# A change to a kernel

A Trainium2 kernel in raw Bass. Each change is traced through the code before it is run; then its result is given, and at the end why.

## The inputs

From the reference program:

~~~python
kernel_name = 'mk_cond_resid_d2_seqx_r8_54c99b'
~~~

The reference program's inputs, by name, type and shape:

~~~text
x: float32 [64, 32, 512]
itok_B_8_3872: int32 [64]
itok_B_2_6: int32 [64]
L0_cond_log_dt: float32 [32]
L0_cond_C: float32 [32, 64, 2]
L0_cond_log_A_real: float32 [32, 64]
L0_cond_A_imag: float32 [32, 64]
L0_cond_D: float32 [32]
L1_cond_W_gate: float32 [1376, 512]
L1_cond_W_up: float32 [1376, 512]
L1_cond_W_down: float32 [512, 1376]
L1_cond_A_gate: float32 [1, 16, 16, 512]
L1_cond_B_gate: float32 [1, 16, 1376, 16]
L1_cond_A_up: float32 [1, 16, 16, 512]
L1_cond_B_up: float32 [1, 16, 1376, 16]
L1_cond_A_down: float32 [1, 16, 16, 1376]
L1_cond_B_down: float32 [1, 16, 512, 16]
~~~

## The kernel

This version passes the check below. Parts that the changes do not touch are left out, as marked.

~~~python
from contextlib import ExitStack
import concourse.bass as bass
from concourse import mybir
F32 = mybir.dt.float32
F32R = mybir.dt.float32r
I32 = mybir.dt.int32
ALU = mybir.AluOpType
ACT = mybir.ActivationFunctionType
P = 128
NB, NH, NL = 64, 32, 512
KB = NL // P
NM = 64
NF = 1376
FB = -(-NF // P)
FLAST = NF - (FB - 1) * P
R = 16
BT = 4
NT = NB // BT
LR = BT * R
CH = [(0, 512), (512, 512), (1024, NF - 1024)]
NC = len(CH)
BLK = [(0, 4), (4, 4), (8, 3)]
WG = 2 * NF
BW = WG + NL
AW = KB * 2 * R + FB * R
DA_W = 288
DB_W = NL - DA_W
RS = 3
RC = 4
PAIRS = NH // 2
PA, PB = 32, 16
HG = 8
NG = NH // HG
LOG2E, LN2_HI = 1.4426950408889634, 0.693359375
LN2_LO = 0.6931471805599453 - LN2_HI
PI = 3.141592653589793
PI_HI = 3.140625
PI_LO = PI - PI_HI
MAGIC = 12582912.0
ABS_BITS = 0x7FFFFFFF
SCALE = 0.5
N_PRM = 6
def chunk_col(c, up):
    return 2 * CH[c][0] + up * CH[c][1]
def program(nc, xT, xr, wgu, wd, atab, btab, prm, lens, idx, out):
    top = ExitStack()
    with top:
        def sem(name):
            return top.enter_context(nc.semaphore(name))
        def sb(scope, name, shape, dt=F32):
            return scope.enter_context(nc.sbuf_tensor(name, shape, dt))
        kpad = nc.dram_tensor("kpad", (NH, P + NL), F32, kind="Internal")
# ... lines 53 to 66 left out
            small = sb(pk, "small", [P, 28, NH])
            prm_sb = sb(pk, "prm_sb", [P, N_PRM, NH])
            lvec = sb(pk, "lvec", [P, PA + PB])
# ... lines 70 to 78 left out
        with ExitStack() as pa:
            toep = sb(pa, "toep", [P, RC, 2, NL])
            um = sb(pa, "um", [P, RC, 2 * KB * NB])
            cv = sb(pa, "cv", [P, 2, 2 * KB * NB])
            len_i = sb(pa, "len_i", [P, NB], I32)
            len_f = sb(pa, "len_f", [P, NB])
            lcol = sb(pa, "lcol", [P, 2, KB])
            lmask = sb(pa, "lmask", [P, 2, KB, NB])
            stage = sb(pa, "stage", [P, RS, 2 * 512])
        b_raw.append(sb(top, "b_raw1", [LR, 2 * 512]))
# ... lines 89 to 97 left out
        t_hi = sb(top, "t_hi", [P, 2, P], F32R)
        t_lo = sb(top, "t_lo", [P, 2, P], F32R)
        td_m = sb(top, "td_m", [P, 2, LR])
        td_hi = sb(top, "td_hi", [P, P], F32R)
        td_lo = sb(top, "td_lo", [P, P], F32R)
        ht_hi = sb(top, "ht_hi", [P, FB, P], F32R)
        ht_lo = sb(top, "ht_lo", [P, FB, P], F32R)
        ps_g = [top.enter_context(nc.psum_tensor(f"ps_g{i}", [P, 512], F32)) for i in range(2)]
        ps_u = [top.enter_context(nc.psum_tensor(f"ps_u{i}", [P, 512], F32)) for i in range(2)]
        ps_da = top.enter_context(nc.psum_tensor("ps_da", [P, 512], F32))
        ps_db = top.enter_context(nc.psum_tensor("ps_db", [P, 512], F32))
        ps_x = [top.enter_context(nc.psum_tensor(f"ps_x{i}", [P, 512], F32)) for i in range(2)]
        ps_k = [ps_da, ps_db]
        ps_c = [ps_g[0], ps_g[1], ps_u[0], ps_u[1]]
        prm_in, len_in, idx_in = sem("prm_in"), sem("len_in"), sem("idx_in")
        x_in = [sem(f"x_in{g}") for g in range(NG)]
        stage_in = [sem(f"stage_in{i}") for i in range(RS)]
        stage_hi, stage_lo = sem("stage_hi"), sem("stage_lo")
        consts, ident_s, amask_ok, amask_ps, amaskt_ok = (sem("consts"), sem("ident_s"), sem("amask_ok"), sem("amask_ps"),
                                                 sem("amaskt_ok"))
        dar_ok = sem("dar_ok")
        steps = sem("steps")
        logmag, mag_done, trig_in, trig_done = sem("logmag"), sem("mag_done"), sem("trig_in"), sem("trig_done")
        ang_in, ang_out, tab_ready = sem("ang_in"), sem("ang_out"), sem("tab_ready")
        k_ps, k_ready, zero_out = sem("k_ps"), sem("k_ready"), sem("zero_out")
        k_out = [sem(f"k_out{g}") for g in range(NG)]
        toep_in = [sem(f"toep_in{i}") for i in range(RC)]
        um_in = [sem(f"um_in{i}") for i in range(RC)]
        um_ready, conv_ps, conv_sb, x1_pool = sem("um_ready"), sem("conv_ps"), sem("conv_sb"), sem("x1_pool")
        x1_dve = sem("x1_dve")
        a_in = sem("a_in")
        ag_ok = sem("ag_ok")
        b_in = [sem("b_in0"), sem("b_in1")]
        bd_in = sem("bd_in")
        b_hi, b_lo = sem("b_hi"), sem("b_lo")
        bd_hi, bd_lo = sem("bd_hi"), sem("bd_lo")
        ad_hi, ad_lo = sem("ad_hi"), sem("ad_lo")
        xt_ok, xhi_ok, xlo_ok = sem("xt_ok"), sem("xhi_ok"), sem("xlo_ok")
        a_ps, tm_ok, thi_ok, tlo_ok = sem("a_ps"), sem("tm_ok"), sem("thi_ok"), sem("tlo_ok")
        g_ps, u_ps, silu_ok, act_ok = sem("g_ps"), sem("u_ps"), sem("silu_ok"), sem("act_ok")
        ht_ps, hthi_ok, htlo_ok = sem("ht_ps"), sem("hthi_ok"), sem("htlo_ok")
        ad_ps = sem("ad_ps")
        res_ps, res_ok = sem("res_ps"), sem("res_ok")
# ... lines 141 to 143 left out
        def wait(eng, s, v):
            if not isinstance(v, int) or v > 0:
                eng.wait_ge(s, v)
        def tiles(eng, body):
            body(0, 0, True, False)
            with eng.Fori(0, NT // 2 - 1) as a:
                body(a, 1, False, False)
                body(a + 1, 0, False, False)
            body(NT // 2 - 1, 1, False, True)
        def chunk_uses(a, q, c):
            return NC * a + (NC * q + c) // 2
        pieces = []
        for c in range(NC):
            for kb in range(KB):
                cols = slice(chunk_col(c, 0), chunk_col(c, 0) + 2 * CH[c][1])
                pieces.append((wgu[kb * P:(kb + 1) * P, cols], w_hi[:, kb, cols], w_lo[:, kb, cols], P, (2 * CH[c][1],)))
        for f0 in range(0, FB - 1, 2):
            pieces.append((wd[f0 * P:(f0 + 2) * P, :].rearrange("(g p) n -> p g n", p=P),
                           wd_hi[:, f0:f0 + 2, 0:NL], wd_lo[:, f0:f0 + 2, 0:NL], P, (2, NL)))
        pieces.append((wd[(FB - 1) * P:NF, :], wd_hi[0:FLAST, FB - 1, 0:NL], wd_lo[0:FLAST, FB - 1, 0:NL], FLAST, (NL,)))
        NP_GU = KB * NC
        def staged(n):
            shape = pieces[n][4]
            size = shape[0] * (shape[1] if len(shape) > 1 else 1)
            v = stage[0:pieces[n][3], n % RS, 0:size]
            return v.rearrange("p (g n) -> p g n", g=2) if len(shape) > 1 else v
        DT, NAR, DAR, DAI = 8, 9, 10, 11
        block = top.enter_context(nc.Block())
        @block.sync
        def _(sp):
            def load_piece(n):
                wait(sp, stage_lo, n - RS + 1)
                sp.dma_start(staged(n), pieces[n][0]).then_inc(stage_in[n % RS], 16)
            def load_x(g):
                hs = slice(g * HG, (g + 1) * HG)
                w = HG * KB * NB
                sp.dma_start(x[:, hs, :, :].rearrange("p h k b -> p (h k b)"),
                             xT[:, g * w:(g + 1) * w]).then_inc(x_in[g], 16)
            def store_taps(g):
                sp.wait_ge(k_ready, g + 1)
                dst = bass.AP(tensor=kpad, offset=g * HG * (P + NL) + P, ap=[[PB, PA], [P + NL, HG], [1, PB]])
                sp.dma_start(dst, k_sb[:, g, :, :]).then_inc(k_out[g], 16)
            def load_toep(pair, slot, group, first):
                sp.wait_ge(k_out[group], 16)
                if not first:
                    sp.wait_ge(conv_ps, pair - RC + 1)
                src = bass.AP(tensor=kpad, offset=pair * (2 * (P + NL)) + 1, ap=[[1, P], [P + NL, 2], [1, NL]])
                sp.dma_start(toep[:, slot, :, :], src).then_inc(toep_in[slot], 16)
            def load_um(pair, slot, first):
                if not first:
                    sp.wait_ge(conv_ps, pair - RC + 1)
                sp.dma_start(um[:, slot, :], xr[bass.ds(pair * P, P), :]).then_inc(um_in[slot], 16)
            def indices(a, q):
                return [sp.value_load(idx_sb[0:1, bass.ds((2 * a + q) * BT + b, 1)], min_val=0, max_val=15)
                        for b in range(BT)]
            def load_a(a, q, ids):
                wait(sp, ag_ok, 2 * a + q)
                wait(sp, ad_lo, 2 * a + q)
                for b in range(BT):
                    src = atab[bass.ds(ids[b], 1), :, :].rearrange("a p n -> (a p) n")
                    sp.dma_start(a_raw[:, b, :], src).then_inc(a_in, 16)
            sp.dma_start(prm_sb[:, :, :], prm.rearrange("p (a h) -> p a h", a=N_PRM)).then_inc(prm_in, 16)
            load_piece(0)
            load_piece(1)
            sp.dma_start(len_i[:, :], lens.partition_broadcast(P)).then_inc(len_in, 16)
            sp.dma_start(idx_sb[0:1, :], idx.partition_broadcast(1)).then_inc(idx_in, 16)
            sp.wait_ge(consts, 1)
            sp.dma_start(kpad.ap()[:, 0:P], zeros[:, :]).then_inc(zero_out, 16)
            load_piece(2)
            for pair in range(RC):
                load_um(pair, pair, True)
            load_x(0)
            load_piece(3)
            load_x(1)
            load_piece(4)
            load_x(2)
            load_piece(5)
            load_piece(6)
            load_piece(7)
            sp.wait_ge(idx_in, 16)
            ids0 = indices(0, 0)
            store_taps(0)
            load_piece(8)
            sp.wait_ge(zero_out, 16)
            for pair in range(RC):
                load_toep(pair, pair, 0, True)
            store_taps(1)
            load_piece(9)
            for pair in range(RC, 2 * RC):
                load_toep(pair, pair % RC, 1, False)
                load_um(pair, pair % RC, False)
            store_taps(2)
            load_piece(10)
            for pair in range(2 * RC, PAIRS):
                load_toep(pair, pair % RC, pair // RC, False)
                load_um(pair, pair % RC, False)
                if pair == 2 * RC:
                    store_taps(3)
                if pair == 2 * RC + 2:
                    load_x(3)
            def load_b(a, q, c, ids):
                n = NC * (2 * a + q) + c
                wait(sp, b_lo, 2 * n - 2)
                slot, w = (NC * q + c) % 2, 2 * CH[c][1]
                for b in range(BT):
                    src = btab[bass.ds(ids[b], 1), :, chunk_col(c, 0):chunk_col(c, 0) + w].rearrange("a r n -> (a r) n")
                    sp.dma_start(b_raw[slot][b * R:(b + 1) * R, 0:w], src).then_inc(b_in[slot], 16)
            def load_bd(a, q, ids):
                wait(sp, bd_lo, 2 * a + q)
                for b in range(BT):
                    src = btab[bass.ds(ids[b], 1), :, WG:BW].rearrange("a r n -> (a r) n")
                    sp.dma_start(bd_raw[b * R:(b + 1) * R, :], src).then_inc(bd_in, 16)
            def store(a, q):
                t = 2 * a + q
                sp.wait_ge(y_ok, 2 * t + 2)
                sp.dma_start(out[bass.ds(t * P, P), :], y_sb[:, :]).then_inc(y_out, 16)
            load_a(0, 0, ids0)
            load_piece(11)
            load_b(0, 0, 0, ids0)
            load_piece(12)
            load_piece(13)
            sp.wait_ge(conv_ps, PAIRS - RC + 2)
            load_b(0, 0, 1, ids0)
            load_bd(0, 0, ids0)
            for n in range(14, len(pieces)):
                load_piece(n)
            def body(a, q, first, last):
                load_b(a, q, 2, indices(a, q))
                na, nq = (a, 1) if q == 0 else (a + 1, 0)
                if not last:
                    ids = indices(na, nq)
                    load_b(na, nq, 0, ids)
                if not first:
                    store(*((a, 0) if q == 1 else (a - 1, 1)))
                if not last:
                    load_a(na, nq, ids)
                    load_bd(na, nq, ids)
                    load_b(na, nq, 1, ids)
# ... lines 282 to 288 left out
        def _(pool):
            nc.gpsimd.memset(zeros[:, :], 0.0).then_inc(consts, 1)
            nc.gpsimd.iota(lvec[:, 0:PA], pattern=[[PB, PA]], base=0, channel_multiplier=0,
                           allow_small_or_imprecise_dtypes=True).then_inc(consts, 1)
            nc.gpsimd.iota(lvec[:, PA:PA + PB], pattern=[[1, PB]], base=0, channel_multiplier=0,
                           allow_small_or_imprecise_dtypes=True).then_inc(consts, 1)
            for i in range(2):
                nc.gpsimd.iota(lcol[:, i, :], pattern=[[P, KB]], base=(P - 1, 0)[i], channel_multiplier=(-1, 1)[i],
                               allow_small_or_imprecise_dtypes=True).then_inc(consts, 1)
            nc.gpsimd.memset(half_pi[:, :], PI / 2).then_inc(consts, 1)
            nc.gpsimd.memset(ident[:, :], 0.0).then_inc(ident_s, 1)
            pool.wait_ge(ident_s, 1)
# ... lines 301 to 314 left out
            def split_lo(n):
                pool.wait_ge(stage_hi, n + 1)
                nc.gpsimd.tensor_tensor(pieces[n][2], staged(n), pieces[n][1].bitcast(F32),
                                        ALU.subtract).then_inc(stage_lo, 1)
            def add_conv(pair):
                pool.wait_ge(conv_sb, pair + 1)
                v = x[:, 2 * pair:2 * pair + 2, :, :].rearrange("p h k b -> p (h k b)")
                nc.gpsimd.tensor_tensor(v, v, cv[:, pair % 2, :], ALU.add).then_inc(x1_pool, 1)
            split_lo(0)
            pool.wait_ge(consts, 6)
            pool.wait_ge(dar_ok, 1)
            for g in range(NG):
                shape = [P, HG, PA + PB]
                nc.gpsimd.tensor_tensor(gg[:, g], small[:, DAR, g * HG:(g + 1) * HG].unsqueeze(2).broadcast_to(shape),
                                        lvec[:, :].unsqueeze(1).broadcast_to(shape), ALU.mult).then_inc(logmag, 1)
            for n in range(1, 10):
                split_lo(n)
# ... lines 332 to 334 left out
            def pack_a(t):
                src = a_raw[:, :, 0:KB * 2 * R].rearrange("p b (k r) -> p k b r", r=R)
                nc.gpsimd.tensor_copy(a_gu[:, :, :, :], src).then_inc(ag_ok, 1)
            split_lo(10)
            pool.wait_ge(a_in, 16 * BT)
            pack_a(0)
            for n in range(11, len(pieces)):
                split_lo(n)
            def body(a, q, first, last):
                if not last:
                    t = 2 * a + q + 1
                    pool.wait_ge(res_ps, t)
                    pool.wait_ge(xlo_ok, t)
                    pool.wait_ge(a_ps, t)
                    pool.wait_ge(a_in, 16 * BT * (t + 1))
                    pool.wait_ge(x1_dve, PAIRS - RC)
                    nc.gpsimd.tensor_copy(xt[:, :, :].rearrange("p k (h b) -> p k h b", b=BT),
                                          x[:, :, :, bass.ds(t * BT, BT)].rearrange("p h k b -> p k h b")
                                          ).then_inc(xt_ok, 1)
                    pack_a(t)
            tiles(pool, body)
        @block.scalar
        def _(act):
            def split_hi(n):
                act.wait_ge(stage_in[n % RS], 16 * (n // RS + 1))
                nc.scalar.copy(pieces[n][1], staged(n)).then_inc(stage_hi, 1)
            def trig(g):
                s = g % 2
                act.wait_ge(trig_in, g + 1)
                if g >= 2:
                    act.wait_ge(k_ps, g - 1)
                nc.scalar.activation(e1[0:NM, s, :, :], ab[0:NM, s, :, :], ACT.Sin, bias=half_pi[0:NM, :],
                                     scale=-1.0).then_inc(trig_done, 1)
                nc.scalar.activation(e1[NM:P, s, :, :], rr[NM:P, s, :, :], ACT.Sin).then_inc(trig_done, 1)
                nc.scalar.activation(e2[0:NM, s, :, :], rr[0:NM, s, :, 0:PA], ACT.Sin).then_inc(trig_done, 1)
                nc.scalar.activation(e2[NM:P, s, :, :], ab[NM:P, s, :, 0:PA], ACT.Sin, bias=half_pi[NM:P, :],
                                     scale=-1.0).then_inc(trig_done, 1)
            split_hi(0)
            split_hi(1)
            split_hi(2)
            act.wait_ge(consts, 6)
            act.wait_ge(logmag, NG)
            nc.scalar.activation(gg[:, :, :, :], gg[:, :, :, :], ACT.Exp).then_inc(mag_done, 1)
            act.wait_ge(ang_in, 1)
            nc.scalar.activation(small[:, 16, :], small[:, 14, :], ACT.Sin).then_inc(ang_out, 1)
            nc.scalar.activation(small[:, 17, :], small[:, 15, :], ACT.Sin, bias=half_pi[:, :],
                                 scale=-1.0).then_inc(ang_out, 1)
            first_piece = [3, 8, 9, 9, NP_GU]
            for g in range(NG):
                trig(g)
                for n in range(first_piece[g], first_piece[g + 1]):
                    split_hi(n)
            act.wait_ge(k_ready, NG)
            for g in range(NG):
                act.wait_ge(k_out[g], 16)
            def x_hi_part(a, q, first):
                t = 2 * a + q
                act.wait_ge(xt_ok, t + 1)
                if first:
                    act.wait_ge(conv_ps, PAIRS)
                else:
                    wait(act, u_ps, NC * (t - 1))
                nc.scalar.copy(x_hi[:, q, :, :], xt[:, :, :]).then_inc(xhi_ok, 1)
            def b_hi_part(a, q, c, up):
                n = NC * (2 * a + q) + c
                slot, w = (NC * q + c) % 2, CH[c][1]
                if up == 0:
                    act.wait_ge(b_in[slot], 16 * BT * (chunk_uses(a, q, c) + 1))
                wait(act, u_ps if up else g_ps, n)
                nc.scalar.copy(b_spl[0:LR, up, 0:w], b_raw[slot][:, up * w:(up + 1) * w]).then_inc(b_hi, 1)
            def body(a, q, first, last):
                t = 2 * a + q
                na, nq = (a, 1) if q == 0 else (a + 1, 0)
                act.wait_ge(tm_ok, t + 1)
                wait(act, u_ps, NC * t)
                for up in range(2):
                    src = t_m[up * LR:(up + 1) * LR, :, :].rearrange("p h b -> p (h b)")
                    nc.scalar.copy(t_hi[0:LR, up, :], src).then_inc(thi_ok, 1)
                    nc.scalar.copy(t_hi[LR:P, up, :], src).then_inc(thi_ok, 1)
                if not first:
                    td_hi_part(t - 1)
                def silu(c):
                    n = NC * t + c
                    act.wait_ge(g_ps, n + 1)
                    wait(act, ht_ps, n - 1)
                    s, w = (NC * q + c) % 2, CH[c][1]
                    nc.scalar.activation(h_act[:, s, 0:w], ps_g[s][:, 0:w], ACT.Silu).then_inc(silu_ok, 1)
                def ht_hi_part(c):
                    act.wait_ge(ht_ps, NC * t + c + 1)
                    if c == 0 and first:
                        act.wait_ge(stage_lo, len(pieces))
                    elif c == 0:
                        act.wait_ge(down_ps, t)
                    evacuate(c)
                def evacuate(c):
                    f0, nf = BLK[c]
                    bank = [0, 1, 1][c]
                    if c < NC - 1:
                        nc.scalar.copy(ht_hi[:, f0:f0 + nf, :],
                                       ps_x[bank][:, 0:nf * P].rearrange("p (f t) -> p f t", t=P)).then_inc(hthi_ok, 1)
                    else:
                        nc.scalar.copy(ht_hi[:, f0:f0 + nf - 1, :],
                                       ps_x[bank][:, 0:(nf - 1) * P].rearrange("p (f t) -> p f t", t=P)).then_inc(hthi_ok, 1)
                        nc.scalar.copy(ht_hi[0:FLAST, f0 + nf - 1, :],
                                       ps_x[bank][0:FLAST, (nf - 1) * P:nf * P]).then_inc(hthi_ok, 1)
# ... lines 440 to 451 left out
                nc.scalar.copy(bd_spl[0:LR, :], bd_raw[:, :]).then_inc(bd_hi, 1)
                if first:
                    split_hi(16)
                    split_hi(17)
# ... lines 456 to 459 left out
                silu(2)
                if not last:
                    b_hi_part(na, nq, 0, 0)
                    b_hi_part(na, nq, 0, 1)
                ht_hi_part(1)
                act.wait_ge(res_ps, t + 1)
                wait(act, y_out, 16 * t)
                nc.scalar.copy(y_sb[:, :], ps_x[0][:, :]).then_inc(res_ok, 1)
                if not last:
                    x_hi_part(na, nq, False)
                ht_hi_part(2)
            def td_hi_part(t):
                act.wait_ge(td_ps, t + 1)
                wait(act, y_ps, t)
                nc.scalar.copy(td_hi[:, :], ps_x[1][:, 0:P]).then_inc(tdhi_ok, 1)
            x_hi_part(0, 0, True)
            b_hi_part(0, 0, 0, 0)
            b_hi_part(0, 0, 0, 1)
            split_hi(12)
            split_hi(13)
            tiles(act, body)
            td_hi_part(NT - 1)
        @block.vector
        def _(dve):
            count = [0]
            def step(ins, now=True):
                count[0] += 1
                ins.then_inc(steps, 1)
                if now:
                    dve.wait_ge(steps, count[0])
            def sm(i, n=1):
                return small[:, i:i + n, :]
            V = nc.vector
            def exp_parts(src, at, n):
                q_, s_, r_, k_ = sm(at, n), sm(at + n, n), sm(at + 2 * n, n), sm(at + 3 * n, n)
                step(V.tensor_scalar(r_, src, 88.0, -87.0, ALU.min, ALU.max))
                step(V.tensor_scalar(s_, r_, LOG2E, MAGIC + 127.0, ALU.mult, ALU.add))
                step(V.tensor_scalar(k_, s_, MAGIC + 127.0, None, ALU.subtract))
                step(V.tensor_scalar(s_.bitcast(I32), s_.bitcast(I32), 23, None, ALU.logical_shift_left))
                step(V.scalar_tensor_tensor(out=r_, in0=k_, scalar=-LN2_HI, in1=r_, op0=ALU.mult, op1=ALU.add))
                step(V.scalar_tensor_tensor(out=r_, in0=k_, scalar=-LN2_LO, in1=r_, op0=ALU.mult, op1=ALU.add))
                step(V.tensor_scalar(q_, r_, 1 / 5040, None, ALU.mult))
                for c in (1 / 720, 1 / 120, 1 / 24, 1 / 6, 1 / 2, 1.0):
                    step(V.scalar_tensor_tensor(out=q_, in0=q_, scalar=c, in1=r_, op0=ALU.add, op1=ALU.mult))
                return q_, s_
            def stt(o, i, i0, s, i1, op0, op1):
                step(V.scalar_tensor_tensor(out=sm(o), in0=sm(i0), scalar=s, in1=i1, op0=op0, op1=op1))
            step(V.memset(sgn[0:NM, :], 1.0), False)
            step(V.memset(sgn[NM:P, :], -1.0), False)
            prm_ = lambda i, n=1: prm_sb[:, i:i + n, :]
            dve.wait_ge(prm_in, 16)
            q_, s_ = exp_parts(prm_(0, 2), 0, 2)
            step(V.scalar_tensor_tensor(out=sm(8, 2), in0=q_, scalar=1.0, in1=s_, op0=ALU.add, op1=ALU.mult))
            V.scalar_tensor_tensor(out=sm(DAR), in0=sm(NAR), scalar=-1.0, in1=sm(DT), op0=ALU.mult,
                                   op1=ALU.mult).then_inc(dar_ok, 1)
            step(V.tensor_tensor(sm(DAI), prm_(2), sm(DT), ALU.mult))
            dve.wait_ge(consts, 6)
            step(V.tensor_scalar(sm(12), sm(DAI), 0.5, None, ALU.mult))
            step(V.tensor_scalar(sm(13), sm(12), 1 / PI, MAGIC, ALU.mult, ALU.add))
            step(V.tensor_scalar(sm(13), sm(13), MAGIC, None, ALU.subtract))
            step(V.scalar_tensor_tensor(out=sm(14), in0=sm(13), scalar=-PI_HI, in1=sm(12), op0=ALU.mult, op1=ALU.add))
            step(V.scalar_tensor_tensor(out=sm(14), in0=sm(13), scalar=-PI_LO, in1=sm(14), op0=ALU.mult, op1=ALU.add))
            V.tensor_scalar(sm(15).bitcast(I32), sm(14).bitcast(I32), ABS_BITS, None, ALU.bitwise_and).then_inc(ang_in, 1)
            def phases(g):
                s = g % 2
                hs = slice(g * HG, (g + 1) * HG)
                shape = [P, HG, PA + PB]
                lv = lvec[:, :].unsqueeze(1).broadcast_to(shape)
                dai = small[:, DAI, hs].unsqueeze(2).broadcast_to(shape)
                t_, r_, a_ = th[:, s], rr[:, s], ab[:, s]
                step(V.tensor_tensor(r_, dai, lv, ALU.mult))
                step(V.tensor_scalar(t_, r_, 1 / PI, MAGIC, ALU.mult, ALU.add))
                step(V.tensor_scalar(a_, t_, MAGIC, None, ALU.subtract))
                step(V.scalar_tensor_tensor(out=r_, in0=a_, scalar=-PI_HI, in1=r_, op0=ALU.mult, op1=ALU.add))
                step(V.scalar_tensor_tensor(out=r_, in0=a_, scalar=-PI_LO, in1=r_, op0=ALU.mult, op1=ALU.add))
                V.tensor_scalar(a_.bitcast(I32), r_.bitcast(I32), ABS_BITS, None, ALU.bitwise_and).then_inc(trig_in, 1)
            phases(0)
            dve.wait_ge(dar_ok, 1)
            q_, s_ = exp_parts(sm(DAR), 0, 1)
            step(V.tensor_tensor(sm(4), q_, s_, ALU.mult))
            step(V.scalar_tensor_tensor(out=sm(4), in0=s_, scalar=-1.0, in1=sm(4), op0=ALU.add, op1=ALU.add))
            dve.wait_ge(ang_out, 2)
            SI, CO, EM = 16, 17, 4
            step(V.tensor_tensor(sm(19), sm(SI), sm(SI), ALU.mult))
            step(V.tensor_scalar(sm(20), sm(19), -2.0, 1.0, ALU.mult, ALU.add))
            step(V.tensor_tensor(sm(20), sm(20), sm(EM), ALU.mult))
            step(V.scalar_tensor_tensor(out=sm(20), in0=sm(19), scalar=-2.0, in1=sm(20), op0=ALU.mult, op1=ALU.add))
            step(V.tensor_tensor(sm(21), sm(SI), sm(CO), ALU.mult))
            step(V.tensor_scalar(sm(21), sm(21), 2.0, None, ALU.mult))
            step(V.scalar_tensor_tensor(out=sm(21), in0=sm(EM), scalar=1.0, in1=sm(21), op0=ALU.add, op1=ALU.mult))
            XR, YI = 20, 21
            step(V.tensor_tensor(sm(22), sm(NAR), sm(NAR), ALU.mult), False)
            step(V.tensor_tensor(sm(23), prm_(2), prm_(2), ALU.mult))
            step(V.tensor_tensor(sm(22), sm(22), sm(23), ALU.add))
            step(V.reciprocal(sm(22), sm(22)))
            step(V.tensor_tensor(sm(23), sm(YI), prm_(2), ALU.mult), False)
            step(V.tensor_tensor(sm(24), sm(XR), sm(NAR), ALU.mult))
            step(V.tensor_tensor(sm(23), sm(23), sm(24), ALU.subtract))
            step(V.tensor_tensor(sm(23), sm(23), sm(22), ALU.mult), False)
            step(V.tensor_tensor(sm(24), sm(XR), prm_(2), ALU.mult), False)
            step(V.tensor_tensor(sm(25), sm(YI), sm(NAR), ALU.mult))
            step(V.scalar_tensor_tensor(out=sm(24), in0=sm(24), scalar=-1.0, in1=sm(25), op0=ALU.mult, op1=ALU.subtract))
            step(V.tensor_tensor(sm(24), sm(24), sm(22), ALU.mult))
            step(V.tensor_tensor(sm(25), prm_(3), sm(23), ALU.mult), False)
            step(V.tensor_tensor(sm(26), prm_(4), sm(24), ALU.mult))
            step(V.tensor_tensor(sm(25), sm(25), sm(26), ALU.subtract))
            step(V.tensor_tensor(sm(26), prm_(3), sm(24), ALU.mult), False)
            step(V.tensor_tensor(sm(27), prm_(4), sm(23), ALU.mult))
            step(V.tensor_tensor(sm(26), sm(26), sm(27), ALU.add))
            step(V.tensor_scalar(sm(25), sm(25), sgn[:, :], 2.0, ALU.mult, ALU.mult))
            step(V.tensor_scalar(sm(26), sm(26), -2.0, None, ALU.mult))
            def taps(g):
                dve.wait_ge(k_ps, g + 1)
                step(V.tensor_copy(k_sb[:, g, :, :], ps_k[g % 2][0:PA, 0:HG * PB].rearrange("a (h b) -> a h b", b=PB)))
                V.tensor_tensor(k_sb[0:1, g, :, 0], k_sb[0:1, g, :, 0], prm_sb[0:1, 5, g * HG:(g + 1) * HG],
                                ALU.add).then_inc(k_ready, 1)
            def tables(g):
                s = g % 2
                hs = slice(g * HG, (g + 1) * HG)
                t_, g_, c1, c2 = th[:, s], gg[:, g], e1[:, s], e2[:, s]
                pr = small[:, 25, hs].unsqueeze(2).broadcast_to([P, HG, PA])
                pi_ = small[:, 26, hs].unsqueeze(2).broadcast_to([P, HG, PA])
                step(V.scalar_tensor_tensor(out=g_.bitcast(I32), in0=t_.bitcast(I32), scalar=31, in1=g_.bitcast(I32),
                                            op0=ALU.logical_shift_left, op1=ALU.bitwise_xor))
                dve.wait_ge(trig_done, 4 * g + 4)
                w_ = ab[:, s, :, 0:PA]
                step(V.tensor_tensor(w_, c1[:, :, 0:PA], pr, ALU.mult), False)
                step(V.tensor_tensor(c2, c2, pi_, ALU.mult))
                step(V.tensor_tensor(c2, c2, w_, ALU.add))
                V.tensor_tensor(c2, c2, g_[:, :, 0:PA], ALU.mult).then_inc(tab_ready, 1)
                V.tensor_tensor(c1[:, :, PA:], c1[:, :, PA:], g_[:, :, PA:], ALU.mult).then_inc(tab_ready, 1)
            def two(v):
                return v.rearrange("p (h n) -> p h n", h=2)
            def mask_input(pair, slot):
                dve.wait_ge(um_in[slot], 4 * (pair - slot) + 16)
                V.tensor_tensor(two(um[:, slot, :]), two(um[:, slot, :]), mask_in, ALU.mult).then_inc(um_ready, 1)
            def mask_output(pair, slot):
                dve.wait_ge(conv_ps, pair + 1)
                V.tensor_tensor(two(cv[:, slot % 2, :]), two(ps_c[slot][:, :]), mask_out, ALU.mult).then_inc(conv_sb, 1)
            def add_conv(pair, slot):
                v = x[:, bass.ds(2 * pair, 2), :, :].rearrange("p h k b -> p (h k b)")
                dve.wait_ge(conv_sb, pair + 1)
                V.tensor_tensor(v, v, cv[:, slot % 2, :], ALU.add).then_inc(x1_dve, 1)
            dve.wait_ge(mag_done, 1)
            tables(0)
            dve.wait_ge(len_in, 16)
            step(V.tensor_copy(len_f[:, :], len_i[:, :]))
            for i in range(2):
                for kb in range(KB):
                    step(V.tensor_scalar(lmask[:, i, kb, :], len_f[:, :], lcol[:, i, kb:kb + 1], None, ALU.is_gt), False)
            dve.wait_ge(steps, count[0])
            mask_in, mask_out = (lmask[:, i, :, :].rearrange("p k b -> p (k b)").unsqueeze(1).broadcast_to([P, 2, KB * NB])
                                 for i in range(2))
            taps(0)
            phases(1)
            mask_input(0, 0)
            mask_input(1, 1)
            phases(2)
            tables(1)
            mask_input(2, 2)
            mask_input(3, 3)
            taps(1)
            phases(3)
            tables(2)
            mask_output(0, 0)
            mask_input(4, 0)
            taps(2)
            tables(3)
            mask_input(5, 1)
            mask_output(1, 1)
            taps(3)
            for pair in (2, 3):
                dve.wait_ge(x1_pool, pair - 1)
                mask_output(pair, pair)
            mask_input(6, 2)
            dve.wait_ge(x1_pool, RC)
            for g in range(1, NG - 1):
# ... lines 637 to 652 left out
            V.tensor_copy(amask_t[:, :], ps_x[0][:, 0:LR]).then_inc(amaskt_ok, 1)
            def x_lo_part(a, q, first):
                t = 2 * a + q
                dve.wait_ge(xhi_ok, t + 1)
                V.tensor_tensor(x_lo[:, q, :, :], xt[:, :, :], x_hi[:, q, :, :].bitcast(F32),
                                ALU.subtract).then_inc(xlo_ok, 1)
            def b_lo_part(a, q, c, up):
                n = NC * (2 * a + q) + c
                slot, w = (NC * q + c) % 2, CH[c][1]
                dve.wait_ge(b_hi, 2 * n + up + 1)
                V.tensor_tensor(b_spl[LR:P, up, 0:w], b_raw[slot][:, up * w:(up + 1) * w],
                                b_spl[0:LR, up, 0:w].bitcast(F32), ALU.subtract).then_inc(b_lo, 1)
            def td_lo_part(t):
                dve.wait_ge(tdhi_ok, t + 1)
                V.tensor_tensor(td_lo[:, :], ps_x[1][:, 0:P], td_hi[:, :].bitcast(F32), ALU.subtract).then_inc(tdlo_ok, 1)
            def finish(t):
                dve.wait_ge(y_ps, t + 1)
                dve.wait_ge(res_ok, t + 1)
                V.tensor_tensor(y_sb[:, 0:DA_W], y_sb[:, 0:DA_W], ps_da[:, 0:DA_W], ALU.add).then_inc(y_ok, 1)
                V.tensor_tensor(y_sb[:, DA_W:NL], y_sb[:, DA_W:NL], ps_db[:, 0:DB_W], ALU.add).then_inc(y_ok, 1)
            def body(a, q, first, last):
                t = 2 * a + q
                na, nq = (a, 1) if q == 0 else (a + 1, 0)
# ... lines 676 to 680 left out
                for up in range(2):
                    rows = slice(up * LR, (up + 1) * LR)
                    src = t_m[rows, :, :].rearrange("p h b -> p (h b)")
                    for half in range(2):
                        V.tensor_tensor(t_lo[half * LR:(half + 1) * LR, up, :], src, t_hi[rows, up, :].bitcast(F32),
                                        ALU.subtract).then_inc(tlo_ok, 1)
                if not first:
                    td_lo_part(t - 1)
                def gated(c):
                    n = NC * t + c
                    s, w = (NC * q + c) % 2, CH[c][1]
                    dve.wait_ge(silu_ok, n + 1)
                    dve.wait_ge(u_ps, n + 1)
                    V.tensor_tensor(h_act[:, s, 0:w], h_act[:, s, 0:w], ps_u[s][:, 0:w], ALU.mult).then_inc(act_ok, 1)
                def ht_lo_part(c):
                    f0, nf = BLK[c]
                    bank = [0, 1, 1][c]
                    dve.wait_ge(hthi_ok, (NC + 1) * t + c + 1 + (c == NC - 1))
                    full = nf if c < NC - 1 else nf - 1
                    V.tensor_tensor(ht_lo[:, f0:f0 + full, :],
                                    ps_x[bank][:, 0:full * P].rearrange("p (f t) -> p f t", t=P),
                                    ht_hi[:, f0:f0 + full, :].bitcast(F32), ALU.subtract).then_inc(htlo_ok, 1)
                    if full < nf:
                        V.tensor_tensor(ht_lo[0:FLAST, f0 + full, :], ps_x[bank][0:FLAST, full * P:nf * P],
                                        ht_hi[0:FLAST, f0 + full, :].bitcast(F32), ALU.subtract).then_inc(htlo_ok, 1)
                dve.wait_ge(ad_hi, t + 1)
                ad = a_raw[:, :, KB * 2 * R:AW].rearrange("p b (f r) -> p f b r", r=R)
                cols = lambda w: w[:, :, NL:NL + LR].rearrange("p f (b r) -> p f b r", r=R)
                V.tensor_tensor(cols(wd_lo), ad, cols(wd_hi).bitcast(F32), ALU.subtract).then_inc(ad_lo, 1)
                b_lo_part(a, q, 1, 0)
                gated(0)
# ... lines 712 to 715 left out
                V.tensor_tensor(bd_spl[LR:P, :], bd_raw[:, :], bd_spl[0:LR, :].bitcast(F32),
                                ALU.subtract).then_inc(bd_lo, 1)
                b_lo_part(a, q, 2, 0)
                gated(1)
# ... lines 720 to 743 left out
        def _(pe):
            T = nc.tensor
            def taps(g):
                s = g % 2
                pe.wait_ge(tab_ready, 2 * g + 2)
                if g >= 2:
                    pe.wait_ge(k_ready, g - 1)
                for h in range(HG):
                    last = T.matmul(ps_k[s][0:PA, h * PB:(h + 1) * PB], e2[:, s, h, :], e1[:, s, h, PA:PA + PB],
                                    start=True, stop=True)
                last.then_inc(k_ps, 1)
            def conv(pair, slot, first):
                pe.wait_ge(toep_in[slot], 4 * (pair - slot) + 16)
                pe.wait_ge(um_ready, pair + 1)
                if not first:
                    pe.wait_ge(conv_sb, pair - RC + 1)
                for h in range(2):
                    at = h * KB * NB
                    for d in range(KB):
                        n = (KB - d) * NB
                        last = T.matmul(ps_c[slot][:, at + d * NB:at + KB * NB], toep[:, slot, h, d * P:(d + 1) * P],
                                        um[:, slot, at:at + n], start=(d == 0), stop=(d == KB - 1))
                last.then_inc(conv_ps, 1)
# ... lines 767 to 782 left out
            T.transpose(ps_x[0][:, 0:LR], amask[0:LR, :, :].rearrange("p h b -> p (h b)"),
                        ident[0:LR, 0:LR]).then_inc(amask_ps, 1)
            def body(a, q, first, last):
                t = 2 * a + q
                pe.wait_ge(ag_ok, t + 1)
# ... lines 788 to 791 left out
                for kb in range(KB):
                    w = a_gu[:, 2 * kb:2 * kb + 2, :, :].rearrange("p g b r -> p (g b r)")
                    ins = T.matmul(ps_x[0][:, 0:P], w, xt[:, kb, :], start=(kb == 0), stop=(kb == KB - 1))
                ins.then_inc(a_ps, 1)
                def base(c, up):
                    n = NC * t + c
# ... lines 798 to 810 left out
                def lora(c, up):
                    n = NC * t + c
                    s, w = (NC * q + c) % 2, CH[c][1]
                    ps = (ps_u if up else ps_g)[s]
                    if c == 0 and not up:
                        pe.wait_ge(tlo_ok, 4 * t + 4)
                    pe.wait_ge(b_lo, 2 * n + up + 1)
                    T.matmul(ps[:, 0:w], t_hi[:, up, :], b_spl[:, up, 0:w], start=False, stop=False)
                    T.matmul(ps[:, 0:w], t_lo[:, up, :], b_spl[:, up, 0:w], start=False,
                             stop=True).then_inc(u_ps if up else g_ps, 1)
                def transpose_act(c):
                    f0, nf = BLK[c]
# ... lines 823 to 831 left out
                    for f in range(nf):
                        rows = P if f0 + f < FB - 1 else FLAST
                        ins = T.transpose(ps_x[bank][0:rows, f * P:(f + 1) * P], h_act[:, s, f * P:f * P + rows],
                                          ident[:, :])
                    ins.then_inc(ht_ps, 1)
                def down(f, bank):
                    rows = P if f < FB - 1 else FLAST
                    ps, c0, c1 = ((ps_da, 0, DA_W), (ps_db, DA_W, NL + LR))[bank]
                    for hs, ws in ((ht_hi, wd_hi), (ht_hi, wd_lo), (ht_lo, wd_hi)):
                        ins = T.matmul(ps[:, 0:c1 - c0], hs[0:rows, f, :], ws[0:rows, f, c0:c1],
                                       start=(f == 0 and hs is ht_hi and ws is wd_hi),
                                       stop=(bank == 1 and f == FB - 1 and hs is ht_lo))
                    return ins
                def down_chunk(c):
                    for f in range(BLK[c][0], BLK[c][0] + BLK[c][1]):
                        for bank in range(2):
                            down(f, bank)
# ... lines 849 to 865 left out
                for kb in range(KB):
                    ins = T.transpose(ps_x[0][:, kb * P:(kb + 1) * P], xt[:, kb, :], ident[:, :])
                ins.then_inc(res_ps, 1)
                wait(pe, y_ok, 2 * t)
                if first:
# ... lines 871 to 877 left out
                for f in range(BLK[2][0], FB):
                    ins = down(f, 1)
                ins.then_inc(ad_ps, 1)
                for f in range(BLK[2][0], FB):
                    ins = down(f, 0)
                ins.then_inc(down_ps, 1)
            def transpose_td(t):
                pe.wait_ge(td_ok, t + 1)
                pe.wait_ge(htlo_ok, (NC + 1) * (t + 1))
                T.transpose(ps_x[1][:, 0:P], td_m[:, :, :].rearrange("p a r -> p (a r)"), ident[:, :]).then_inc(td_ps, 1)
            def down_lora(t):
                pe.wait_ge(tdlo_ok, t + 1)
                pe.wait_ge(bd_lo, t + 1)
                for ts, end in ((td_hi, False), (td_lo, True)):
                    T.matmul(ps_da[:, 0:DA_W], ts[:, :], bd_spl[:, 0:DA_W], start=False, stop=end)
                    ins = T.matmul(ps_db[:, 0:DB_W], ts[:, :], bd_spl[:, DA_W:NL], start=False, stop=end,
                                   skip_group_check=True)
                ins.then_inc(y_ps, 1)
            tiles(pe, body)
            transpose_td(NT - 1)
            down_lora(NT - 1)
def kernel(x, itok_B_8_3872, itok_B_2_6, L0_cond_log_dt, L0_cond_C, L0_cond_log_A_real, L0_cond_A_imag, L0_cond_D,
# ... lines 900 to 906 left out
    def interleave(g, u):
        return np.concatenate([m[..., s:s + w] for s, w in CH for m in (g, u)], axis=-1)
# ... lines 909 to 921 left out
    C = np.asarray(L0_cond_C)
# ... lines 923 to 931 left out
    ins = [nc.dram_tensor(k, v.shape, mybir.dt.from_np(v.dtype), kind="ExternalInput").ap() for k, v in arrays.items()]
    out = nc.dram_tensor("out", (NT * P, NL), F32, kind="ExternalOutput").ap()
# ... lines 934 to 938 left out
~~~

## The check

Each version is built for the chip and then run in the instruction-level simulator with its race detector on. The run must end, and the outputs must be finite and agree with the reference within bounds. A version can fail by a data race, a semaphore race, a deadlock, NaN or inf, wrong values, a read of memory that it has not written, or a refusal by the build. The simulator fills memory that was never written with NaN and refuses most reads of bytes that still belong to an earlier tile.

## Change 1, to the kernel above

~~~diff
--- before.py
+++ after.py
@@ -116,6 +116,7 @@
         consts, ident_s, amask_ok, amask_ps, amaskt_ok = (sem("consts"), sem("ident_s"), sem("amask_ok"), sem("amask_ps"),
                                                  sem("amaskt_ok"))
         dar_ok = sem("dar_ok")
+        phase_done, mask_done = sem("phase_done"), sem("mask_done")
         steps = sem("steps")
         logmag, mag_done, trig_in, trig_done = sem("logmag"), sem("mag_done"), sem("trig_in"), sem("trig_done")
         ang_in, ang_out, tab_ready = sem("ang_in"), sem("ang_out"), sem("tab_ready")
@@ -223,17 +224,17 @@
             sp.wait_ge(idx_in, 16)
             ids0 = indices(0, 0)
             store_taps(0)
-            load_piece(8)
             sp.wait_ge(zero_out, 16)
             for pair in range(RC):
                 load_toep(pair, pair, 0, True)
+                if pair % 2:
+                    load_piece(8 + pair // 2)
             store_taps(1)
-            load_piece(9)
+            load_piece(10)
             for pair in range(RC, 2 * RC):
                 load_toep(pair, pair % RC, 1, False)
                 load_um(pair, pair % RC, False)
             store_taps(2)
-            load_piece(10)
             for pair in range(2 * RC, PAIRS):
                 load_toep(pair, pair % RC, pair // RC, False)
                 load_um(pair, pair % RC, False)
@@ -379,7 +380,7 @@
             nc.scalar.activation(small[:, 16, :], small[:, 14, :], ACT.Sin).then_inc(ang_out, 1)
             nc.scalar.activation(small[:, 17, :], small[:, 15, :], ACT.Sin, bias=half_pi[:, :],
                                  scale=-1.0).then_inc(ang_out, 1)
-            first_piece = [3, 8, 9, 9, NP_GU]
+            first_piece = [3, 8, 8, 10, NP_GU]
             for g in range(NG):
                 trig(g)
                 for n in range(first_piece[g], first_piece[g + 1]):
@@ -482,25 +483,31 @@
         @block.vector
         def _(dve):
             count = [0]
-            def step(ins, now=True):
+            def chain(ins, now, beside=None, i=0):
                 count[0] += 1
                 ins.then_inc(steps, 1)
+                if beside is not None:
+                    beside(i)
                 if now:
                     dve.wait_ge(steps, count[0])
+            def step(ins, now=True):
+                chain(ins, now)
             def sm(i, n=1):
                 return small[:, i:i + n, :]
             V = nc.vector
-            def exp_parts(src, at, n):
+            def exp_parts(src, at, n, beside=None):
+                def step(ins, i):
+                    chain(ins, True, beside, i)
                 q_, s_, r_, k_ = sm(at, n), sm(at + n, n), sm(at + 2 * n, n), sm(at + 3 * n, n)
-                step(V.tensor_scalar(r_, src, 88.0, -87.0, ALU.min, ALU.max))
-                step(V.tensor_scalar(s_, r_, LOG2E, MAGIC + 127.0, ALU.mult, ALU.add))
-                step(V.tensor_scalar(k_, s_, MAGIC + 127.0, None, ALU.subtract))
-                step(V.tensor_scalar(s_.bitcast(I32), s_.bitcast(I32), 23, None, ALU.logical_shift_left))
-                step(V.scalar_tensor_tensor(out=r_, in0=k_, scalar=-LN2_HI, in1=r_, op0=ALU.mult, op1=ALU.add))
-                step(V.scalar_tensor_tensor(out=r_, in0=k_, scalar=-LN2_LO, in1=r_, op0=ALU.mult, op1=ALU.add))
-                step(V.tensor_scalar(q_, r_, 1 / 5040, None, ALU.mult))
-                for c in (1 / 720, 1 / 120, 1 / 24, 1 / 6, 1 / 2, 1.0):
-                    step(V.scalar_tensor_tensor(out=q_, in0=q_, scalar=c, in1=r_, op0=ALU.add, op1=ALU.mult))
+                step(V.tensor_scalar(r_, src, 88.0, -87.0, ALU.min, ALU.max), 0)
+                step(V.tensor_scalar(s_, r_, LOG2E, MAGIC + 127.0, ALU.mult, ALU.add), 1)
+                step(V.tensor_scalar(k_, s_, MAGIC + 127.0, None, ALU.subtract), 2)
+                step(V.tensor_scalar(s_.bitcast(I32), s_.bitcast(I32), 23, None, ALU.logical_shift_left), 3)
+                step(V.scalar_tensor_tensor(out=r_, in0=k_, scalar=-LN2_HI, in1=r_, op0=ALU.mult, op1=ALU.add), 4)
+                step(V.scalar_tensor_tensor(out=r_, in0=k_, scalar=-LN2_LO, in1=r_, op0=ALU.mult, op1=ALU.add), 5)
+                step(V.tensor_scalar(q_, r_, 1 / 5040, None, ALU.mult), 6)
+                for i, c in enumerate((1 / 720, 1 / 120, 1 / 24, 1 / 6, 1 / 2, 1.0), 7):
+                    step(V.scalar_tensor_tensor(out=q_, in0=q_, scalar=c, in1=r_, op0=ALU.add, op1=ALU.mult), 7)
                 return q_, s_
             def stt(o, i, i0, s, i1, op0, op1):
                 step(V.scalar_tensor_tensor(out=sm(o), in0=sm(i0), scalar=s, in1=i1, op0=op0, op1=op1))
@@ -514,28 +521,52 @@
                                    op1=ALU.mult).then_inc(dar_ok, 1)
             step(V.tensor_tensor(sm(DAI), prm_(2), sm(DT), ALU.mult))
             dve.wait_ge(consts, 6)
-            step(V.tensor_scalar(sm(12), sm(DAI), 0.5, None, ALU.mult))
-            step(V.tensor_scalar(sm(13), sm(12), 1 / PI, MAGIC, ALU.mult, ALU.add))
-            step(V.tensor_scalar(sm(13), sm(13), MAGIC, None, ALU.subtract))
-            step(V.scalar_tensor_tensor(out=sm(14), in0=sm(13), scalar=-PI_HI, in1=sm(12), op0=ALU.mult, op1=ALU.add))
-            step(V.scalar_tensor_tensor(out=sm(14), in0=sm(13), scalar=-PI_LO, in1=sm(14), op0=ALU.mult, op1=ALU.add))
-            V.tensor_scalar(sm(15).bitcast(I32), sm(14).bitcast(I32), ABS_BITS, None, ALU.bitwise_and).then_inc(ang_in, 1)
-            def phases(g):
+            def phase_step(g, i):
                 s = g % 2
                 hs = slice(g * HG, (g + 1) * HG)
                 shape = [P, HG, PA + PB]
-                lv = lvec[:, :].unsqueeze(1).broadcast_to(shape)
-                dai = small[:, DAI, hs].unsqueeze(2).broadcast_to(shape)
                 t_, r_, a_ = th[:, s], rr[:, s], ab[:, s]
-                step(V.tensor_tensor(r_, dai, lv, ALU.mult))
-                step(V.tensor_scalar(t_, r_, 1 / PI, MAGIC, ALU.mult, ALU.add))
-                step(V.tensor_scalar(a_, t_, MAGIC, None, ALU.subtract))
-                step(V.scalar_tensor_tensor(out=r_, in0=a_, scalar=-PI_HI, in1=r_, op0=ALU.mult, op1=ALU.add))
-                step(V.scalar_tensor_tensor(out=r_, in0=a_, scalar=-PI_LO, in1=r_, op0=ALU.mult, op1=ALU.add))
-                V.tensor_scalar(a_.bitcast(I32), r_.bitcast(I32), ABS_BITS, None, ALU.bitwise_and).then_inc(trig_in, 1)
-            phases(0)
+                if i > 0:
+                    dve.wait_ge(phase_done, 5 * g + i)
+                if i == 0:
+                    ins = V.tensor_tensor(r_, small[:, DAI, hs].unsqueeze(2).broadcast_to(shape),
+                                          lvec[:, :].unsqueeze(1).broadcast_to(shape), ALU.mult)
+                elif i == 1:
+                    ins = V.tensor_scalar(t_, r_, 1 / PI, MAGIC, ALU.mult, ALU.add)
+                elif i == 2:
+                    ins = V.tensor_scalar(a_, t_, MAGIC, None, ALU.subtract)
+                elif i == 3:
+                    ins = V.scalar_tensor_tensor(out=r_, in0=a_, scalar=-PI_HI, in1=r_, op0=ALU.mult, op1=ALU.add)
+                elif i == 4:
+                    ins = V.scalar_tensor_tensor(out=r_, in0=a_, scalar=-PI_LO, in1=r_, op0=ALU.mult, op1=ALU.add)
+                else:
+                    ins = V.tensor_scalar(a_.bitcast(I32), r_.bitcast(I32), ABS_BITS, None, ALU.bitwise_and)
+                ins.then_inc(phase_done if i < 5 else trig_in, 1)
+            def phases(g, first=0):
+                for i in range(first, 6):
+                    phase_step(g, i)
+            def length_mask_step(i):
+                if i == 0:
+                    dve.wait_ge(len_in, 16)
+                    V.tensor_copy(len_f[:, :], len_i[:, :]).then_inc(mask_done, 1)
+                elif i <= 2 * KB:
+                    if i == 1:
+                        dve.wait_ge(mask_done, 1)
+                    side, kb = divmod(i - 1, KB)
+                    V.tensor_scalar(lmask[:, side, kb, :], len_f[:, :], lcol[:, side, kb:kb + 1], None,
+                                    ALU.is_gt).then_inc(mask_done, 1)
+            beside = lambda i: phase_step(0, i)
+            chain(V.tensor_scalar(sm(12), sm(DAI), 0.5, None, ALU.mult), True, beside, 0)
+            chain(V.tensor_scalar(sm(13), sm(12), 1 / PI, MAGIC, ALU.mult, ALU.add), True, beside, 1)
+            chain(V.tensor_scalar(sm(13), sm(13), MAGIC, None, ALU.subtract), True, beside, 2)
+            chain(V.scalar_tensor_tensor(out=sm(14), in0=sm(13), scalar=-PI_HI, in1=sm(12), op0=ALU.mult, op1=ALU.add),
+                  True, beside, 3)
+            chain(V.scalar_tensor_tensor(out=sm(14), in0=sm(13), scalar=-PI_LO, in1=sm(14), op0=ALU.mult, op1=ALU.add),
+                  True, beside, 4)
+            V.tensor_scalar(sm(15).bitcast(I32), sm(14).bitcast(I32), ABS_BITS, None, ALU.bitwise_and).then_inc(ang_in, 1)
+            phase_step(0, 5)
             dve.wait_ge(dar_ok, 1)
-            q_, s_ = exp_parts(sm(DAR), 0, 1)
+            q_, s_ = exp_parts(sm(DAR), 0, 1, length_mask_step)
             step(V.tensor_tensor(sm(4), q_, s_, ALU.mult))
             step(V.scalar_tensor_tensor(out=sm(4), in0=s_, scalar=-1.0, in1=sm(4), op0=ALU.add, op1=ALU.add))
             dve.wait_ge(ang_out, 2)
@@ -602,16 +633,11 @@
                 V.tensor_tensor(v, v, cv[:, slot % 2, :], ALU.add).then_inc(x1_dve, 1)
             dve.wait_ge(mag_done, 1)
             tables(0)
-            dve.wait_ge(len_in, 16)
-            step(V.tensor_copy(len_f[:, :], len_i[:, :]))
-            for i in range(2):
-                for kb in range(KB):
-                    step(V.tensor_scalar(lmask[:, i, kb, :], len_f[:, :], lcol[:, i, kb:kb + 1], None, ALU.is_gt), False)
-            dve.wait_ge(steps, count[0])
             mask_in, mask_out = (lmask[:, i, :, :].rearrange("p k b -> p (k b)").unsqueeze(1).broadcast_to([P, 2, KB * NB])
                                  for i in range(2))
             taps(0)
             phases(1)
+            dve.wait_ge(mask_done, 2 * KB + 1)
             mask_input(0, 0)
             mask_input(1, 1)
             phases(2)
~~~

### Trace

1. Hunks in order.
- Two new semaphores, `phase_done` and `mask_done`.
- SP queue: pieces 8 and 9 move into the loop of the toep loads of group 0, and piece 10 moves ahead of the group 1 loads. This touches `stage` slots, `stage_in` and `stage_lo`.
- ACT: `first_piece` becomes `[3, 8, 8, 10, NP_GU]`.
- DVE: `step` becomes a wrapper over `chain`, which can issue a side instruction before its wait. `exp_parts` takes `beside`.
- DVE: `phases` is cut into `phase_step`, counted on `phase_done`. Phase 0 runs beside the `sm(12..15)` chain.
- DVE: the length masks move into `length_mask_step`, run beside the second `exp_parts`. They write `len_f` and `lmask` and increment `mask_done`.
- DVE: the old mask block and its two waits go, and `dve.wait_ge(mask_done, 2 * KB + 1)` comes before `mask_input(0, 0)`.

2. Can the new piece order stall? `load_piece(n)` waits for `stage_lo` at n-2: 6 for piece 8, 7 for piece 9 and 8 for piece 10. ACT casts pieces 0 to 2, then 3 to 7 after `trig(0)`, so Pool's `split_lo` brings `stage_lo` to 8 without needing piece 8. None of the three loads waits on a later load. Closed.

3. Does ACT then block? The ranges are 3..7 after trig(0), none after trig(1), 8 and 9 after trig(2), and 10 and 11 (`NP_GU` = 4*3 = 12) after trig(3). trig(2) needs `trig_in` 3 and `k_ps` 1. `trig_in` 3 comes from `phases(2)`, which follows `mask_input(1, 1)`, and that needs only um pair 1, loaded early. Piece 10 is loaded after `store_taps(1)`, which needs `k_ready` 2. That follows DVE `taps(1)`, tables(1) and trig(1), all ahead of split 10. Piece 11 loads after the pair loop, which needs `conv_ps` up to 12. Pool leaves its `range(1, 10)` loop after piece 9 and goes on to left-out lines before `split_lo(10)`. trig(3) comes before both casts, so the tables are not held by them. No cycle shows in printed lines.

4. Phase counts: `phase_step(g, i)` for i in 0..4 increments `phase_done`, and i = 5 increments `trig_in`. For g = 0, step 1 waits 1 and step 5 waits 5. For g = 1, step 1 waits 6 = 5*1+1 after five earlier increments plus that of step 0. For g = 3, the last wait is 20, the total. Every increment is on the Vector engine, and each dependent step waits for its predecessor. Closed.

5. Phase 0 inputs: `small[:, DAI]` is produced by a `step` that waits, and `lvec` is covered by `dve.wait_ge(consts, 6)`. The side writes go to `th`, `rr` and `ab`, while the main chain writes `sm(12..14)`. The final `sm(15)` instruction reads `sm(14)` after chain 4 has waited. Closed by that wait.

6. The first `exp_parts` call has `beside=None`, so `chain` skips the side call. The inner `step(ins, i)` shadows the outer one only in that function, so the signatures match.

7. Second `exp_parts` with `length_mask_step`: which indices reach it? The first seven calls pass 0 to 6. The loop is `for i, c in enumerate((...), 7)`, so i runs 7 to 12, but the call ends `ALU.mult), 7)`. The index passed is the literal 7 on all six trips.

8. What do those indices write? KB = 512/128 = 4, so masks need i = 1..8 with `divmod(i - 1, 4)`:
- i = 0 copies `len_f`.
- i = 1..4 write `lmask[:, 0, 0..3]`.
- i = 5 and 6 write `lmask[:, 1, 0]` and `lmask[:, 1, 1]`.
- i = 7 gives divmod(6, 4) = (1, 2), so `lmask[:, 1, 2]` is written six times.
- i = 8, which would be (1, 3), never comes.

So `lmask[:, 1, 3, :]` has no writer. The only other writer, the old double loop, is removed by the diff.

9. Does the gate stop it? `mask_done` gets 1 + 6 + 6 = 13 increments, and the wait asks for 9. It passes after the third write of `[1, 2]`, so there is no hang, and the missing block stays hidden.

10. Are the six writes of `lmask[:, 1, 2]` a race? Between two of them stands one chain instruction and a wait on `steps` for the chain instruction before the earlier write, so no semaphore directly orders neighbouring writes. They are on one engine, with identical bytes. The Trainium skill says the next Vector op does not start until the pipe empties when held, and warns that same-engine read-after-write is unsafe. It does not state a hazard for write-after-write. A report here is possible, not certain. The later read in `mask_output` comes after many `steps` waits on the same engine.

11. Who reads the missing block? `mask_out` is `lmask[:, 1, :, :]` flattened to 256 columns and broadcast over two heads. `mask_output(0, 0)` multiplies `ps_c[0]` by it into `cv[:, 0, :]`, so columns 192..255 of each head take the unwritten operand. The input masks (`side` 0) are all complete, so `mask_input` is clean.

12. What value is there? Never-written SBUF holds NaN in the simulator, and NaN times a finite sum is NaN. Unless a read is refused first, Pool's `add_conv(0)` puts it in `x` for kb = 3. `xt` takes x for every kb, and unless a read is refused first, matmuls and residual transposes carry it to `out`. Lines 53 to 66 are left out, so whether `pa` reuses bytes of an earlier scope cannot be read. If it did and they had been written, the simulator could refuse the read instead.

13. Are the other mask operands ready? `lcol` is covered by consts 6, `len_i` by `len_in` 16 and `len_f` by `mask_done` 1. Closed.

14. Weighing: the certain fault, on every schedule, is the literal 7 that leaves `lmask[:, 1, 3, :]` unwritten while the gate at 9 passes. It is met first at `mask_output(0, 0)`. The repeated writes in step 10 are a lesser possibility, as is a report of it as an unwritten read. The forecast is NaN.

Verdict before the run: it produces NaN or inf (chance of passing: 3 in 100).

### Result

The version failed with a data race.

~~~text
RaceCondition: Single-core race (core 0)
WRITE(lmask) without proper synchronization with prior op WRITE(lmask) which is DVE instruction #46, but this WRITE is only synchronized with DVE instructions through #45.
Prior Instruction I-1635 : DVE TensorScalarPtr out=[dt.float32@lmask_set+384:[[512, 128], [1, 64]]] in=[dt.float32@len_f_set:[[64, 128], [1, 64]], dt.float32@lcol_set+6:[[8, 128], [1, 1]]] op0=AluOpType.is_gt reverse0=False op1=AluOpType.bypass reverse1=False apply_transpose=False is_tensor_scalar_addr=False is_scalar_tensor_tensor=False is_tensor_tensor_scan=False negate_second_output=False  update:S[mask_done]++1
Current Instruction I-1638 : DVE TensorScalarPtr out=[dt.float32@lmask_set+384:[[512, 128], [1, 64]]] in=[dt.float32@len_f_set:[[64, 128], [1, 64]], dt.float32@lcol_set+6:[[8, 128], [1, 1]]] op0=AluOpType.is_gt reverse0=False op1=AluOpType.bypass reverse1=False apply_transpose=False is_tensor_scalar_addr=False is_scalar_tensor_tensor=False is_tensor_tensor_scan=False negate_second_output=False  update:S[mask_done]++1
~~~

## Trying a fix

Steps 7, 8 and 10 found it: the literal 7 sends every `enumerate` trip to `divmod(6, 4)`, so I-1635 and I-1638 both write `lmask_set+384`, block (1, 2), and only DVE #45 is synchronized. The repair must pass `i`, which also fills block (1, 3).

~~~diff
--- before.py
+++ after.py
@@ -508,5 +508,5 @@
                 step(V.tensor_scalar(q_, r_, 1 / 5040, None, ALU.mult), 6)
                 for i, c in enumerate((1 / 720, 1 / 120, 1 / 24, 1 / 6, 1 / 2, 1.0), 7):
-                    step(V.scalar_tensor_tensor(out=q_, in0=q_, scalar=c, in1=r_, op0=ALU.add, op1=ALU.mult), 7)
+                    step(V.scalar_tensor_tensor(out=q_, in0=q_, scalar=c, in1=r_, op0=ALU.add, op1=ALU.mult), i)
                 return q_, s_
             def stt(o, i, i0, s, i1, op0, op1):
~~~

Indices 0 to 12 now arrive once each: one copy, eight distinct mask blocks, and nothing for 9 to 12. `mask_done` reaches exactly 9, the count of the gate before `mask_input(0, 0)`, so no write repeats, no block stays unwritten and the gate covers all. The remaining risk is a fault hidden behind the early race, in the new piece order or `phase_done` waits; the printed waits show none, so a pass is likely. Chance of passing: 93 in 100.

The patched version passed the check.

The run confirms the one-argument patch, though the patched version was not run on a chip. It cures the fault: each mask block is written once, and `lmask[:, 1, 3, :]` gains its writer. It adds no wait and gives up neither the interleaving nor any other part of the change. Waiting on `mask_done` between the repeated writes would have quieted the report but left that block unwritten. The new piece order passed with the rest, not tested alone; Pool's lines between the `range(1, 10)` loop and `split_lo(10)` are partly left out, so the printed code alone does not settle it.

## Why change 1 failed

The deciding rule comes from the message: a second write of the same bytes needs the first to be synchronised, even when both are on the Vector engine. The `steps` wait in `chain` does not count the mask write's own increment. Before the change the double loop wrote each block once, and `dve.wait_ge(steps, count[0])` covered all the writes.

The reported pair writes equal values. The same literal would still harm a chip, because `mask_out` would read a block that nothing wrote (not run).

The trace in hindsight. Step 10 found the pair and described its order correctly: the wait is "for the chain instruction before the earlier write". It then said "A report here is possible, not certain", leaning on one engine and identical bytes. Neither is an ordering that the checker accepts between two writes on the Vector engine: it takes a wait or an explicit drain, and none between two neighbouring writes covers the earlier one, so the report was certain.

Step 14 carried this over by calling the repeated writes "a lesser possibility" and by saying that the fault is "met first" at `mask_output(0, 0)`. The second `exp_parts` runs well before `mask_output(0, 0)` on the same queue, so the race comes earlier.

Step 9 miscounts. Indices 0 to 6 give 7 increments, so the gate at 9 opens at the second write of `[1, 2]`, not the third.

The missing block of steps 8 and 11 is a real second fault from the same line; the NaN it was forecast to give was not run.

To carry over. When side instructions are interleaved into a chain, list the index each trip passes. Check that every block has a writer, since a gate that counts increments does not tell which writes made them, and that the awaited semaphore covers any side write whose bytes a later trip rewrites. This checker reports an uncovered rewrite even when both writes are on the Vector engine with equal values, and before any later NaN.
